# A change to a kernel

A Trainium2 kernel in raw Bass. Each change is traced through the code before it is run; then its result is given, and at the end why.

## The inputs

From the reference program:

~~~python
kernel_name = 'mk_xattn_seq_d2_seqx_r4_de43a6'
~~~

The reference program's inputs, by name, type and shape:

~~~text
x: float32 [16, 128, 256]
ctx_768: float32 [16, 128, 192]
L0_xattn_ln1_w: float32 [256]
L0_xattn_ln1_b: float32 [256]
L0_xattn_ln2_w: float32 [192]
L0_xattn_ln2_b: float32 [192]
L0_xattn_ln3_w: float32 [256]
L0_xattn_ln3_b: float32 [256]
L0_xattn_Wq: float32 [256, 256]
L0_xattn_Wkv: float32 [192, 512]
L0_xattn_Wproj: float32 [256, 256]
L0_xattn_bproj: float32 [256]
L0_xattn_W1: float32 [256, 1024]
L0_xattn_b1: float32 [1024]
L0_xattn_W2: float32 [1024, 256]
L0_xattn_b2: float32 [256]
L1_xattn_norm_w: float32 [256]
L1_xattn_wq: float32 [256, 256]
L1_xattn_wkv: float32 [192, 512]
L1_xattn_wout: float32 [256, 256]
~~~

## The kernel

This version passes the check below. Parts that the changes do not touch are left out, as marked.

~~~python
import concourse.bass as bass
from concourse import mybir
from contextlib import ExitStack
fp32 = mybir.dt.float32
fp32r = mybir.dt.float32r
ALU = mybir.AluOpType
ACT = mybir.ActivationFunctionType
AX = mybir.AxisListType
NB, TOK, C1, C2, H = 16, 128, 256, 192, 16
HD = C1 // H
HID = 4 * C1
KT = C1 // 128
C2B = C2 - 128
NG = 4
GH = H // NG
MH = 128 // HD
VW = HD + 1
HM = HID // 128
NP = NB // 2
EPS = 1e-5
# ... lines 21 to 26 stand in the diff
QUARTERS = 4
def known(n):
    return isinstance(n, int)
def ok(tile):
    return not known(tile) or 0 <= tile < NB
def wait(eng, sem, count):
    if not known(count) or count > 0:
        eng.wait_ge(sem, count)
def upto(tile):
    return min(tile, NB) if known(tile) else tile
def at(step, *numbers):
    for s in numbers:
# ... lines 39 to 44 left out
    at(step, *range(behind, stop))
def build(nc, x, ctx, ln1_w, ln1_b, ln2_w, ln2_b, ln3_w, ln3_b, Wq, Wkv, Wproj, bproj, W1, b1, W2, b2,
          norm_w, wq, wkv, wout, rope, halves, picks, out):
    es = ExitStack()
    with es:
        def sb(name, *shape, dtype=fp32):
            return es.enter_context(nc.sbuf_tensor(name, list(shape), dtype))
        def ps(name):
            return es.enter_context(nc.psum_tensor(name, [128, 512], fp32))
        def sem(name):
            return es.enter_context(nc.semaphore(name))
        ident = sb("ident", 128, 128)
# ... lines 57 to 63 stand in the diff
        qkT_r = sb("qkT_r", 128, RING, 2, 4, TOK, dtype=fp32r)
        masked = sb("masked", 128, RING, 2, 4, 2, TOK, dtype=fp32r)
        pair = masked[:, :, :, 0:KT, :, :]
        vals = sb("vals", 128, 2, H, VW)
        rot_a, rot_b, rot_sq, qk_unit = (sb(n, 128, 512) for n in ("rot_a", "rot_b", "rot_sq", "qk_unit"))
        PT = sb("PT", 128, NG, 512)
        oT = sb("oT", 128, 512)
        on = sb("on", 128, C1)
        onT = sb("onT", 128, KT, TOK)
        row_sums_inv = sb("row_sums_inv", 128, H)
        row_max = sb("row_max", 128, H)
        max_cols = sb("max_cols", 128, 2, QUARTERS, 32)
        maxT = sb("maxT", 128, TOK, dtype=fp32r)
        picks_t = sb("picks_t", 128, GH)
        picks_wide = sb("picks_wide", 128, GH, TOK, dtype=fp32r)
        ln1_rows = sb("ln1_rows", 128, 2, C1)
        ln2_rows = sb("ln2_rows", 128, 2, C2)
        stats = sb("stats", 128, 2, 12)
        wait_carrier = sb("wait_carrier", 128, 1)
        mean_var = sb("mean_var", 128, 2, 4)
# ... lines 84 to 86 left out
        Wkv_s = sb("Wkv_s", 128, 2, 2 * C1)
        wq_s = sb("wq_s", 128, KT, C1)
        wkv_s = sb("wkv_s", 128, 2, 2 * C1)
        Wproj_s = sb("Wproj_s", 128, KT, C1)
        W1_s = sb("W1_s", 128, KT, HID)
        W2_s = sb("W2_s", 128, HM, C1)
        y_out = Wq_s
        wout_s = sb("wout_s", 128, KT, C1)
        wq_r = sb("wq_r", 128, 2, KT, C1, dtype=fp32r)
        wkv_r = sb("wkv_r", 128, 2, 2, 2 * C1, dtype=fp32r)
        wout_r = sb("wout_r", 128, 2, KT, C1, dtype=fp32r)
        inT_r = sb("inT_r", 128, 2, 2, 4, TOK, dtype=fp32r)
        onT_r = sb("onT_r", 128, 2, KT, TOK, dtype=fp32r)
# ... lines 100 to 102 left out
        bproj_row = sb("bproj_row", 128, C1)
        b2_row = sb("b2_row", 128, C1)
        halves_t = sb("halves_t", 128, 2)
        rope_t = sb("rope_t", 128, 2, HD)
        W1_hi, W1_lo = (sb(n, 128, KT, HID, dtype=fp32r) for n in ("W1_hi", "W1_lo"))
        W2_hi, W2_lo = (sb(n, 128, HM, C1, dtype=fp32r) for n in ("W2_hi", "W2_lo"))
        lnT_hi, lnT_lo = (sb(n, 128, KT, 2 * TOK, dtype=fp32r) for n in ("lnT_hi", "lnT_lo"))
        hT_hi, hT_lo = (sb(n, 128, HM, 2 * TOK, dtype=fp32r) for n in ("hT_hi", "hT_lo"))
        hT = W1_s[:, :, :].rearrange("p k (m n) -> p (k m) n", n=2 * TOK)
        mean_sq = sb("mean_sq", 128, 2, 1)
        mean_sq_eps = sb("mean_sq_eps", 128, 2, 1)
        rms_inv = sb("rms_inv", 128, 2, 1)
        x_sq = W2_s[:, HM - 1, :]
        rot = W2_s[:, 0:4, :].rearrange("p (j k) n -> p j (k n)", j=2)
        norm_sq, norm_sq_min, norm_inv = (sb(n, 128, 2, 2 * H) for n in ("norm_sq", "norm_sq_min", "norm_inv"))
        banks_s = es.enter_context(nc.psum_tensor("banks_s", [128, 4, 512], fp32))
        bank_s = [banks_s[:, n, :] for n in range(4)]
        bank_o = ps("bank_o")
# ... lines 121 to 128 stand in the diff
        w1_hi_done, w1_lo_done, w2_hi_done, w2_lo_done = (sem(k) for k in ("w1_hi_done", "w1_lo_done", "w2_hi_done", "w2_lo_done"))
        def att_sems(n):
            names = ("stats_raw", "stats_ready", "var_ready", "rstd_ready", "norm_done", "in_transposed", "inT_ready",
                     "qk_mm", "v_mm", "v_ready", "scores", "exped", "av", "oT_ready", "o_back", "recip", "on_ready", "on_transposed", "onT_ready",
                     "proj_mm", "res_ready", "bias_added")
            return {k: sem(f"{n}_{k}") for k in names}
        A, C = att_sems("a"), att_sems("c")
        a_centred, a_qk_hi, a_qk_lo, a_masked_hi, a_masked_lo = (
            sem(f"a_{k}") for k in ("centred", "qk_hi", "qk_lo", "masked_hi", "masked_lo"))
        a_maxed, a_max_hi, a_max_lo, a_max_turned, a_maxT, a_shifted = (
            sem(f"a_{k}") for k in ("maxed", "max_hi", "max_lo", "max_turned", "maxT", "shifted"))
        c_inT_hi, c_inT_lo, c_onT_lo, wc_hi, wc_lo = (sem(k) for k in ("c_inT_hi", "c_inT_lo", "c_onT_lo", "wc_hi", "wc_lo"))
        c_loaded = [sem(f"c_loaded{j}") for j in range(2)]
        c_stored = [sem(f"c_stored{j}") for j in range(2)]
        c_rope, c_turned, c_rot, c_rot_sq, c_norm_sq, c_norm_min, c_norm_inv, c_unit, c_unit_hi, c_unit_lo = (
            sem(f"c_{k}") for k in ("rope", "turned", "rot", "rot_sq", "norm_sq", "norm_min", "norm_inv", "unit", "unit_hi", "unit_lo"))
        b_stats_raw, b_stats, b_var, b_rstd, b_norm, b_bias, b_T, b_lnT_hi, b_lnT_lo, b_w1, b_gelu, b_hT_hi, b_hT_lo, b_w2, b_x = (
            sem(f"b_{k}") for k in ("stats_raw", "stats", "var", "rstd", "norm", "bias", "T", "lnT_hi", "lnT_lo", "w1", "gelu",
# ... lines 147 to 152 left out
        def each(col, n, width):
            return col.unsqueeze(2).broadcast_to([128, n, width])
        def quad(q):
            return slice(32 * q, 32 * q + 32)
        def by_quad(ap):
            return ap.rearrange("p (q t e) -> p q t e", q=QUARTERS, t=KT)
        def by_tile(ap):
            return ap.rearrange("p (t q e) -> p q t e", q=QUARTERS, t=KT)
        def part(u):
            return slice(2 * u, 2 * u + 2)
        def w1_part(w, u):
            return w[:, u % 2, HID // 2 * (u // 2):HID // 2 * (u // 2 + 1)]
        @block.sync
        def _(sp):
            def load_in(t, j, loaded):
                if loaded is in_loaded:
# ... lines 169 to 192 stand in the diff
                    sp.wait_ge(C["in_transposed"], s + 1)
                    load_in(s + 2, j, c_loaded)
                if ok(s - 7):
# ... lines 196 to 204 stand in the diff
            pipeline(sp, step_c, 0, STEPS_C, peeled=8, behind=NB - 2)
            for j in range(2):
                sp.wait_ge(c_stored[j], NP * LOADED)
        @block.gpsimd
        def _(pool):
            nc.gpsimd.memset(ident[:, :], 0.0).then_inc(ident_ready, 1)
            nc.gpsimd.memset(minus_half[:, :], -0.5).then_inc(const_ready, 1)
            nc.gpsimd.memset(eps_t[:, :], EPS).then_inc(const_ready, 1)
            pool.wait_ge(ident_ready, 1)
            nc.gpsimd.affine_select(out=ident[:, :], in_=ident[:, :], compare_op=ALU.not_equal, fill=1.0, base=0,
                                    pattern=[[-1, 128]], channel_multiplier=1).then_inc(ident_ready, 1)
            nc.gpsimd.memset(vals[:, :, :, :], 1.0).then_inc(ones_ready, 1)
            def inverse_std(t):
                if ok(t):
                    j = t % 2
                    pool.wait_ge(A["stats_ready"], 2 * t + 2)
                    nc.gpsimd.tensor_tensor(var_eps[:, j, :], mean_var[:, j, 1:4:2], eps_t[:, :], ALU.add)\
                        .then_inc(A["var_ready"], 1)
                    pool.wait_ge(A["var_ready"], t + 1)
                    nc.gpsimd.tensor_tensor(rstd[:, j, :], var_eps[:, j, :], minus_half[:, 0:2], ALU.pow)\
                        .then_inc(A["rstd_ready"], 1)
            def residual_bias(t):
# ... lines 227 to 233 stand in the diff
                if ok(t):
                    r = t % RING
                    pool.wait_ge(a_qk_lo, t + 1)
                    wait(pool, a_shifted, t - 2)
                    for half in range(2):
                        ones = halves_t[:, half:half + 1].unsqueeze(2).broadcast_to([128, 4, TOK])
                        nc.gpsimd.tensor_tensor(masked[:, r, 1, :, half, :], qkT_r[:, r, 1, :, :].bitcast(fp32), ones, ALU.mult)\
                            .then_inc(a_masked_lo, 1)
            def step_a(s):
                inverse_std(s)
                residual_bias(s)
# ... lines 245 to 253 stand in the diff
                nc.gpsimd.tensor_tensor(var_eps[:, :, 0], mean_var[:, :, 1], eps_t[:, :], ALU.add).then_inc(b_var, 1)
                pool.wait_ge(b_var, p + 1)
                nc.gpsimd.tensor_tensor(rstd[:, :, 0], var_eps[:, :, 0], minus_half[:, 0:2], ALU.pow).then_inc(b_rstd, 1)
                pool.wait_ge(b_norm, 2 * p + 2)
                for j in range(2):
                    nc.gpsimd.tensor_tensor(tile_of(2 * p + j), tile_of(2 * p + j), b2_row[:, :], ALU.add).then_inc(b_bias, 1)
# ... lines 260 to 266 stand in the diff
            pool.wait_ge(w2_hi_done, 4)
            for u in range(4):
                nc.gpsimd.tensor_tensor(W2_lo[:, part(u), :], W2_s[:, part(u), :], W2_hi[:, part(u), :].bitcast(fp32), ALU.subtract)\
                    .then_inc(w2_lo_done, 1)
            with pool.Fori(0, NP - 2) as i:
                norm_b(i + 2)
            def rms(t, j):
                if ok(t):
                    pool.wait_ge(C["stats_ready"], t + 1)
                    nc.gpsimd.tensor_tensor(mean_sq_eps[:, j, :], mean_sq[:, j, :], eps_t[:, 0:1], ALU.add)\
                        .then_inc(C["var_ready"], 1)
                    pool.wait_ge(C["var_ready"], t + 1)
                    nc.gpsimd.tensor_tensor(rms_inv[:, j, :], mean_sq_eps[:, j, :], minus_half[:, 0:1], ALU.pow)\
                        .then_inc(C["rstd_ready"], 1)
            def head_norms(t, j):
                if ok(t):
                    pool.wait_ge(c_norm_min, t + 1)
                    nc.gpsimd.tensor_tensor(norm_inv[:, j, :], norm_sq_min[:, j, :], minus_half[:, :], ALU.pow)\
                        .then_inc(c_norm_inv, 1)
            def step_c(p, j):
                s = 2 * p + j
                rms(s, j)
                head_norms(s - 2, j)
            pipeline(pool, step_c, 0, STEPS_C, peeled=8)
        @block.scalar
        def _(act):
            for n, v in enumerate((ln1_w, ln1_b)):
                act.dma_start(ln1_rows[:, n, :], v.unsqueeze(0).broadcast_to([128, C1])).then_inc(ln_rows_loaded, LOADED)
# ... lines 295 to 300 stand in the diff
                    wait(act, A["v_mm"], t - 1)
                    nc.scalar.activation(inT[:, t % 2, :, :], bank_t[:, :].rearrange("p (a b) -> p a b", a=4), ACT.Copy)\
                        .then_inc(A["inT_ready"], 1)
            def queries_keys_hi(t):
                if ok(t):
                    act.wait_ge(A["qk_mm"], t + 1)
                    wait(act, a_shifted, t - 2)
                    nc.scalar.activation(qkT_r[:, t % RING, 0, :, :], bank_qk[:, :].rearrange("p (a b) -> p a b", a=4), ACT.Copy)\
                        .then_inc(a_qk_hi, 1)
            def masked_hi(t):
                if ok(t):
                    act.wait_ge(a_qk_hi, t + 1)
                    for half in range(2):
                        nc.scalar.activation(masked[:, t % RING, 0, :, half, :], qkT_r[:, t % RING, 0, :, :].bitcast(fp32),
                                             ACT.Copy, scale=halves_t[:, half:half + 1]).then_inc(a_masked_hi, 1)
# ... lines 316 to 320 left out
            def maxima_T(t):
                if ok(t):
                    act.wait_ge(a_max_turned, t + 1)
                    wait(act, a_shifted, t)
                    nc.scalar.activation(maxT[:, :], bank_qk[:, 0:TOK], ACT.Copy).then_inc(a_maxT, 1)
            def exps_a(t):
                if ok(t):
                    act.wait_ge(a_shifted, t + 1)
                    wait(act, A["av"], t)
                    for h in range(2):
                        nc.scalar.activation(PT[:, 2 * h:2 * h + 2, :], banks_s[:, 2 * h:2 * h + 2, :], ACT.Exp, scale=HD ** -0.5)\
# ... lines 332 to 337 left out
            def on_T(t):
                if ok(t):
                    act.wait_ge(A["on_transposed"], t + 1)
                    wait(act, A["proj_mm"], t)
                    nc.scalar.activation(onT[:, :, :], bank_y[:, 0:C1].rearrange("p (a b) -> p a b", a=KT), ACT.Copy)\
# ... lines 343 to 346 left out
                    act.wait_ge(b_w1, 4 * p)
                nc.scalar.activation(lnT_hi[:, :, :], bank_t[:, :].rearrange("p (a b) -> p a b", a=KT), ACT.Copy)\
                    .then_inc(b_lnT_hi, 1)
            def step_a(s):
                exps_a(s - 4)
                queries_keys_hi(s - 1)
                on_T(s - 5)
                masked_hi(s - 1)
                out_T(s - 4)
                values_a(s - 2)
                maxima_T(s - 3)
# ... lines 358 to 364 stand in the diff
            lnT_b(0, False)
            step_a(NB + 1)
            step_a(NB + 2)
            def gelu_b(p, later, parts=range(4)):
                for u in parts:
                    c = 4 * p + u + 1
                    act.wait_ge(b_w1, c)
                    if later and u == 0:
                        act.wait_ge(b_w2, 2 * p)
                    for k in range(2):
                        m = 2 * u + k
# ... lines 376 to 413 left out
            def units_hi(t, j):
                if ok(t):
                    act.wait_ge(c_turned, t + 1)
                    wait(act, C["scores"], NG * (t - 1))
                    for half in range(2):
                        nc.scalar.activation(pair[:, j, 0, :, half, :], bank_o[:, 0:C1].rearrange("p (a b) -> p a b", a=KT),
                                             ACT.Copy, scale=halves_t[:, half:half + 1]).then_inc(c_unit_hi, 1)
                    nc.scalar.activation(qkT_r[:, j, 0, KT:, :], bank_o[:, C1:].rearrange("p (a b) -> p a b", a=KT), ACT.Copy)\
                        .then_inc(c_unit_hi, 1)
            def exps(t):
                if ok(t):
                    act.wait_ge(C["scores"], NG * t + NG)
                    wait(act, C["av"], t)
                    for h in range(2):
                        nc.scalar.activation(PT[:, 2 * h:2 * h + 2, :], banks_s[:, 2 * h:2 * h + 2, :], ACT.Exp, scale=HD ** 0.5)\
                            .then_inc(C["exped"], 1)
            def out_T_c(t):
                if ok(t):
                    act.wait_ge(C["av"], t + 1)
                    wait(act, C["o_back"], t)
                    nc.scalar.activation(oT[:, :], bank_y[:, :], ACT.Copy).then_inc(C["oT_ready"], 1)
# ... lines 435 to 457 left out
            inputs_hi(1, 1)
            squares(0, 0)
            gelu_b(NP - 1, True, [1])
            mean_square(2, 0)
            gelu_b(NP - 1, True, [2])
            values_c(0, 0)
            gelu_b(NP - 1, True, [3])
            inputs_hi(2, 0)
            squares(1, 1)
            pipeline(act, step_c, 3, STEPS_C, peeled=8)
        @block.tensor
# ... lines 469 to 476 stand in the diff
                                  start=k == 0, stop=k == KT - 1)
                last.then_inc(b1_mm, 1)
            def split_mm(out, a, b):
                for k in range(2):
                    for n, (x, y) in enumerate(HI_LO):
                        last = mm(out, a[:, x, k, :], b[:, y, k, :], start=k == n == 0, stop=k == 1 and n == 2)
                return last
            def inputs_a(t):
                if ok(t):
                    j = t % 2
                    pe.wait_ge(A["norm_done"], 2 * t + 2)
# ... lines 488 to 490 left out
                    for k in range(2):
                        last = nc.tensor.transpose(bank_t[:, 256 + 128 * k:384 + 128 * k], yn[:, j, 128 * k:128 * k + 128], ident[:, :])
                    last.then_inc(A["in_transposed"], 1)
            def queries_keys_a(t):
                if ok(t):
# ... lines 496 to 503 left out
                    for m in range(KT):
                        for k in range(2):
                            last = mm(bank_qk[:, 256 + 128 * m:384 + 128 * m], Wkv_s[:, k, 128 * m:128 * m + 128],
                                      inT[:, j, 2 + k, :], start=k == 0, stop=k == 1)
                    last.then_inc(A["qk_mm"], 1)
            def values_a(t):
                if ok(t):
                    wait(pe, A["v_ready"], t)
                    wait(pe, A["on_ready"], t - 2)
                    for k in range(2):
                        last = mm(bank_o[:, 0:C1], inT[:, t % 2, 2 + k, :], Wkv_s[:, k, C1:], start=k == 0, stop=k == 1)
                    last.then_inc(A["v_mm"], 1)
            def score_terms(t, rows, columns, stop):
                r = t % RING
                for tile in range(KT):
                    for n, (a, b) in enumerate(HI_LO):
                        for g in range(QUARTERS):
                            last = mm(bank_s[g][:, 2 * TOK * tile:2 * TOK * (tile + 1)], qkT_r[quad(g), r, a, rows + tile, :],
# ... lines 522 to 531 left out
            def maxima_a(t):
                if ok(t):
                    pe.wait_ge(a_max_lo, t + 1)
                    pe.wait_ge(a_qk_lo, upto(t + 3))
                    nc.tensor.transpose(bank_qk[:, 0:TOK], max_cols[:, t % 2, :, :].rearrange("p g c -> p (g c)"), ident[:, :])\
                        .then_inc(a_max_turned, 1)
            def shifted_a(t):
                if ok(t):
# ... lines 540 to 543 left out
                    for r in range(GH):
                        for g in range(QUARTERS):
                            last = mm(bank_s[g][:, TOK * r:TOK * (r + 1)], picks_wide[quad(g), r, :], maxT[quad(g), :],
                                      start=False, stop=r == GH - 1)
                    last.then_inc(a_shifted, 1)
            def weighted_a(t):
                if ok(t):
# ... lines 551 to 557 left out
                    for h in range(H):
                        g, block = h % MH // 2, 2 * (h // MH) + h % 2
                        row, col = 32 * (h % GH), 128 * (h // GH)
# ... lines 561 to 571 left out
            def normed_a(t):
                if ok(t):
                    pe.wait_ge(A["on_ready"], t + 1)
                    wait(pe, A["res_ready"], t)
                    for k in range(KT):
                        last = nc.tensor.transpose(bank_y[:, 128 * k:128 * k + 128], on[:, 128 * k:128 * k + 128], ident[:, :])
                    last.then_inc(A["on_transposed"], 1)
            def project_a(t):
                if ok(t):
                    pe.wait_ge(A["onT_ready"], t + 1)
                    for k in range(KT):
                        last = mm(bank_y[:, 0:C1], onT[:, k, :], Wproj_s[:, k, :], start=k == 0, stop=k == KT - 1)
                    last.then_inc(A["proj_mm"], 1)
            def values_out(out, j, g):
                for r in range(GH):
                    last = mm(out[32 * r:32 * r + VW, 128 * g:128 * g + 128], vals[:, j, GH * g + r, :],
# ... lines 588 to 596 left out
            def step_a(s):
                queries_keys_a(s - 1)
                normed_a(s - 5)
                values_a(s - 2)
                scores_a(s - 2)
                weighted_a(s - 4)
                project_a(s - 5)
                maxima_a(s - 3)
                inputs_a(s)
                back_a(s - 4)
                shifted_a(s - 3)
            pe.wait_ge(ident_ready, 2)
            inputs_a(0)
            pe.wait_ge(w_att_loaded, 3 * LOADED)
            pe.wait_ge(w_padded, 1)
            step_a(1)
# ... lines 613 to 623 stand in the diff
            pe.wait_ge(A["oT_ready"], NB - 3)
            turn_b(0)
            step_a(NB + 1)
            step_a(NB + 2)
            def up_b(p, later, parts=range(4)):
                for u in parts:
                    if u == 0:
                        pe.wait_ge(b_lnT_hi, p + 1)
                        pe.wait_ge(b_lnT_lo, p + 1)
                    if later:
                        pe.wait_ge(b_gelu, 4 * p + u - 3)
                    for m in (2 * u, 2 * u + 1):
# ... lines 636 to 640 left out
            def down_b(p, later, both=(range(0, 3), range(3, 4))):
                for parts in both:
                    for j, bank in enumerate((bank_o, bank_y)):
# ... lines 644 to 676 left out
            def inputs_c(t, j, nth):
                if ok(t):
                    pe.wait_ge(C["norm_done"], t + 1)
                    pe.wait_ge(c_loaded[j], LOADED * (nth + 1))
# ... lines 681 to 683 left out
                    for k in range(2):
                        last = nc.tensor.transpose(bank_t[:, 256 + 128 * k:384 + 128 * k], ctx_in[:, j, 128 * k:128 * k + 128], ident[:, :])
                    last.then_inc(C["in_transposed"], 1)
            def queries_keys(t, j):
                if ok(t):
# ... lines 689 to 692 left out
                    split_mm(bank_qk[:, C1:], inT_r[:, j, :, 2:4, :], wkv_r[:, :, :, 0:C1]).then_inc(C["qk_mm"], 1)
            def values_c(t, j):
                if ok(t):
# ... lines 696 to 698 left out
                    split_mm(bank_t[:, 0:C1], inT_r[:, j, :, 2:4, :], wkv_r[:, :, :, C1:]).then_inc(C["v_mm"], 1)
# ... lines 700 to 707 left out
            def scores(t, j):
                if ok(t):
                    pe.wait_ge(c_unit_lo, t + 1)
                    wait(pe, C["exped"], 2 * t)
                    for half in range(KT):
                        for n, (k, q) in enumerate(HI_LO):
                            for g in range(NG):
                                last = mm(bank_s[g][:, 2 * TOK * half:2 * TOK * (half + 1)], qkT_r[quad(g), j, k, KT + half, :],
# ... lines 716 to 718 left out
            def weighted_c(t, j):
                if ok(t):
# ... lines 721 to 723 left out
                    for g in range(NG):
                        last = values_out(bank_y, j, g)
                    last.then_inc(C["av"], 1)
            def back_c(t):
                if ok(t):
                    pe.wait_ge(C["oT_ready"], t + 1)
                    for g in range(NG):
                        last = nc.tensor.transpose(bank_y[:, 128 * g:128 * g + 128], oT[:, 128 * g:128 * g + 128], ident[:, :])
# ... lines 732 to 764 left out
            pe.wait_ge(c_padded, 1)
# ... lines 766 to 771 left out
            inputs_c(2, 0, 1)
            queries_keys(1, 1)
            down_b(NP - 1, True)
            queries_keys(2, 0)
            pe.wait_ge(b_x, NB)
            pe.wait_ge(b_gelu, 4 * NP)
            units_T(0)
            values_c(1, 1)
            inputs_c(3, 1, 1)
            scores(0, 0)
            pipeline(pe, step_c, 4, STEPS_C, peeled=8)
        @block.vector
# ... lines 784 to 800 stand in the diff
                v.scalar_tensor_tensor(w1_part(W1_lo, u), w1_part(W1_s, u), scale, w1_part(W1_hi, u).bitcast(fp32),
                                       ALU.mult, ALU.subtract).then_inc(w1_lo_done, 1)
            def stats_b(p):
                for j in range(2):
                    v.bn_stats(stats[:, j, 0:6], tile_of(2 * p + j)).then_inc(b_stats_raw, 1)
                dve.wait_ge(b_stats_raw, 2 * p + 2)
                v.tensor_copy(wait_carrier[:, :], stats[:, 0, 0:1])
                for j in range(2):
                    v.bn_aggr(mean_var[:, j, 0:2], stats[:, j, 0:6]).then_inc(b_stats, 1)
            def normalise_b(p, later):
                dve.wait_ge(b_stats, 2 * p + 2)
                dve.wait_ge(b_rstd, p + 1)
                if later:
                    dve.wait_ge(b_T, p)
                for j in range(2):
                    v.tensor_scalar(xn[:, j, :], tile_of(2 * p + j), mean_var[:, j, 0:1], rstd[:, j, 0:1],
                                    ALU.subtract, ALU.mult).then_inc(b_norm, 1)
            def split_lnT(p):
                dve.wait_ge(b_lnT_hi, p + 1)
                v.tensor_tensor(lnT_lo[:, :, :], bank_t[:, :].rearrange("p (a b) -> p a b", a=KT), lnT_hi[:, :, :].bitcast(fp32),
                                ALU.subtract).then_inc(b_lnT_lo, 1)
# ... lines 822 to 830 stand in the diff
                    v.bn_aggr(mean_var[:, j, 2:4], stats[:, j, 6:12]).then_inc(A["stats_ready"], 1)
            def normalise(t):
                if ok(t):
                    j = t % 2
                    dve.wait_ge(A["stats_ready"], 2 * t + 2)
# ... lines 836 to 842 stand in the diff
                    v.scalar_tensor_tensor(xn[:, j, :], xn[:, j, :], rstd[:, j, 0:1], ln1_rows[:, 1, :],
                                           ALU.mult, ALU.add).then_inc(A["norm_done"], 1)
                    dve.wait_ge(a_centred, 2 * t + 2)
                    v.scalar_tensor_tensor(yn[:, j, 0:C2], yn[:, j, 0:C2], rstd[:, j, 1:2], ln2_rows[:, 1, :],
                                           ALU.mult, ALU.add).then_inc(A["norm_done"], 1)
            def queries_keys_lo(t):
                if ok(t):
                    r = t % RING
                    dve.wait_ge(a_qk_hi, t + 1)
                    v.tensor_tensor(qkT_r[:, r, 1, :, :], bank_qk[:, :].rearrange("p (a b) -> p a b", a=4),
                                    qkT_r[:, r, 0, :, :].bitcast(fp32), ALU.subtract).then_inc(a_qk_lo, 1)
            def maxima(t):
                if ok(t):
# ... lines 856 to 858 left out
                    for h in range(2):
                        v.tensor_reduce(row_max[:, 8 * h:8 * h + 8],
                                        banks_s[:, 2 * h:2 * h + 2, :].rearrange("p n (r k) -> p (n r) k", k=TOK),
# ... lines 862 to 865 left out
                    v.tensor_copy(max_cols[:, j, :, 0:GH].bitcast(fp32r), by_quarter).then_inc(a_max_hi, 1)
                    dve.wait_ge(a_max_hi, t + 1)
                    v.tensor_tensor(max_cols[:, j, :, GH:2 * GH], by_quarter, max_cols[:, j, :, 0:GH], ALU.subtract)\
                        .then_inc(a_max_lo, 1)
            def heads_a(t):
                if ok(t):
# ... lines 872 to 876 left out
                    v.tensor_tensor(heads(on[:, :]), o[:, :, 0:HD], each(row_sums_inv[:, :], H, HD), ALU.mult)\
                        .then_inc(A["on_ready"], 1)
            def residual_a(t):
                if ok(t):
                    dve.wait_ge(A["proj_mm"], t + 1)
                    dve.wait_ge(A["bias_added"], t + 1)
                    v.tensor_tensor(tile_of(t), tile_of(t), bank_y[:, 0:C1], ALU.add).then_inc(A["res_ready"], 1)
            def step_a(s, stats=statistics, norm=normalise):
                stats(s)
                heads_a(s - 5)
                residual_a(s - 6)
                norm(s)
                queries_keys_lo(s - 1)
                maxima(s - 2)
# ... lines 891 to 899 stand in the diff
            w1_split(0)
            w1_split(1)
            for s in range(5, NB):
                step_a(s)
            dve.wait_ge(A["in_transposed"], NB)
            dve.wait_ge(A["res_ready"], 4)
            stats_b(0)
            heads_a(NB - 5)
            residual_a(NB - 6)
            queries_keys_lo(NB - 1)
            normalise_b(0, False)
# ... lines 911 to 926 left out
            def res_b(p):
                for j, bank in enumerate((bank_o, bank_y)):
# ... lines 929 to 935 left out
                                    ALU.subtract).then_inc(b_hT_lo, 1)
            dve.wait_ge(A["res_ready"], NB)
            split_hT(0)
            split_lnT(1)
            res_b(0)
            def pair_b(n):
                stats_b(n + 1)
                normalise_b(n + 1, True)
                split_hT(n)
                split_lnT(n + 1)
            def split(hi, lo, w, count):
# ... lines 947 to 952 stand in the diff
                v.tensor_scalar(hi, w, scale, None, ALU.mult).then_inc(wc_hi, 1)
                dve.wait_ge(wc_hi, k + 1)
                for t in range(KT):
                    v.scalar_tensor_tensor(lo[:, :, t, :], w[:, :, t, :], scale, hi[:, :, t, :].bitcast(fp32),
                                           ALU.mult, ALU.subtract).then_inc(wc_lo, 1)
            split(wout_r[:, 0], wout_r[:, 1], wout_s[:, :, :], 3)
            with dve.Fori(0, NP - 3) as i:
                pair_b(i + 1)
                res_b(i + 1)
            for k, r in enumerate((128, C2B)):
                split(by_tile(wkv_r[0:r, 0, k, 0:C1]), by_tile(wkv_r[0:r, 1, k, 0:C1]), by_quad(wkv_s[0:r, k, 0:C1]), 4 + 2 * k)
                split(wkv_r[0:r, 0, k, C1:], wkv_r[0:r, 1, k, C1:], wkv_s[0:r, k, C1:], 5 + 2 * k)
            pair_b(NP - 2)
            def normalise_c(t, j):
                if ok(t):
                    dve.wait_ge(C["rstd_ready"], t + 1)
                    wait(dve, C["in_transposed"], t)
                    v.tensor_scalar(xn[:, j, :], tile_of(t), rms_inv[:, j, 0:1], None, ALU.mult).then_inc(C["norm_done"], 1)
# ... lines 971 to 975 left out
            def turns(t):
                if ok(t):
                    dve.wait_ge(C["qk_mm"], t + 1)
                    cos = rope_t[:, 0, :].unsqueeze(1).broadcast_to([128, 2 * H, HD])
                    sin = rope_t[:, 1, :].rearrange("p (s d) -> p s d", s=2).unsqueeze(1).broadcast_to([128, 2 * H, 2, HD // 2])
# ... lines 981 to 994 left out
            def units(t, j):
                if ok(t):
                    dve.wait_ge(c_norm_inv, t + 1)
                    wait(dve, c_turned, t)
                    v.tensor_tensor(heads(qk_unit[:, :], 2 * H), heads(rot[:, j, :], 2 * H),
                                    each(norm_inv[:, j, :], 2 * H, HD), ALU.mult).then_inc(c_unit, 1)
            def units_lo(t, j):
                if ok(t):
                    dve.wait_ge(c_unit_hi, 3 * t + 3)
                    for half in range(2):
                        v.scalar_tensor_tensor(pair[:, j, 1, :, half, :], bank_o[:, 0:C1].rearrange("p (a b) -> p a b", a=KT),
                                               halves_t[:, half:half + 1], pair[:, j, 0, :, half, :].bitcast(fp32),
# ... lines 1007 to 1009 left out
            def heads_out(t):
                if ok(t):
                    o = bank_y[:, :].rearrange("p (h d) -> p h d", h=H)
# ... lines 1013 to 1016 left out
                    v.tensor_tensor(heads(on[:, :]), o[:, :, 0:HD], each(row_sums_inv[:, :], H, HD), ALU.mult)\
# ... lines 1018 to 1023 left out
            def residual_c(t, j, nth):
                if ok(t):
                    dve.wait_ge(C["proj_mm"], t + 1)
                    wait(dve, c_stored[j], LOADED * nth)
# ... lines 1028 to 1063 left out
def kernel(**inputs):
# ... lines 1065 to 1074 left out
    angles = np.einsum('i,j->ij', np.arange(TOK, dtype=np.float32), inv_freq)
    rope = np.stack([np.cos(np.concatenate([angles, angles], -1)),
                     np.concatenate([-np.sin(angles), np.sin(angles)], -1)], 1).astype(np.float32)
    arrays["in_rope"] = rope
    args.append(nc.dram_tensor("in_rope", rope.shape, fp32, kind="ExternalInput").ap())
    halves = np.repeat(np.tile(np.eye(2, dtype=np.float32), (4, 1)), HD, 0)
    arrays["in_halves"] = halves
    args.append(nc.dram_tensor("in_halves", halves.shape, fp32, kind="ExternalInput").ap())
    rows, heads = np.arange(128) % 32, np.arange(GH)
    picks = -((rows[:, None] == heads) | (rows[:, None] == GH + heads)).astype(np.float32)
    arrays["in_picks"] = picks
    args.append(nc.dram_tensor("in_picks", picks.shape, fp32, kind="ExternalInput").ap())
    out = nc.dram_tensor("out_0", (NB, TOK, C1), fp32, kind="ExternalOutput").ap()
# ... lines 1088 to 1090 left out
~~~

## The check

Each version is built for the chip and then run in the instruction-level simulator with its race detector on. The run must end, and the outputs must be finite and agree with the reference within bounds. A version can fail by a data race, a semaphore race, a deadlock, NaN or inf, wrong values, a read of memory that it has not written, or a refusal by the build. The simulator fills memory that was never written with NaN and refuses most reads of bytes that still belong to an earlier tile.

## Change 1, to the kernel above

~~~diff
--- before.py
+++ after.py
@@ -21,6 +21,7 @@
 EPS_L2 = 1e-12
 STEPS_A = NB + 6
 RING = 3
+AHEAD = 4
 STEPS_C = NB + 7
 LOADED = 16
 HI_LO = ((0, 0), (0, 1), (1, 0))
@@ -57,7 +58,7 @@
         eps_t = sb("eps_t", 128, 2)
         minus_half = sb("minus_half", 128, 2 * H)
         x_all = sb("x_all", 128, NB, C1)
-        ctx_in = sb("ctx_in", 128, 2, 2 * 128)
+        ctx_in = sb("ctx_in", 128, AHEAD, 2 * 128)
         xn = sb("xn", 128, 2, C1)
         yn = sb("yn", 128, 2, 2 * 128)
         inT = sb("inT", 128, 2, 4, TOK)
@@ -121,8 +122,10 @@
         bank_y = ps("bank_y")
         bank_t = ps("bank_t")
         bank_qk = ps("bank_qk")
-        in_loaded = [sem(f"in_loaded{j}") for j in range(2)]
+        in_loaded = [sem(f"in_loaded{j}") for j in range(AHEAD)]
         w_att_loaded, w_out_loaded, w_mlp_loaded, w_b1_loaded = sem("w_att"), sem("w_out"), sem("w_mlp"), sem("w_b1")
+        halves_loaded, w1_loaded, bproj_loaded, rope_loaded, act_warm = (
+            sem(k) for k in ("halves", "w1", "bproj", "rope", "act_warm"))
         const_ready, ident_ready, ones_ready, bank_zeroed = (sem(k) for k in ("const", "ident", "ones", "bank_zeroed"))
         a_padded, w_padded, c_padded = sem("a_padded"), sem("w_padded"), sem("c_padded")
         ln_rows_loaded, picks_ready, b1_mm, w_mlp_ready = sem("ln_rows"), sem("picks_ready"), sem("b1_mm"), sem("w_mlp_ready")
@@ -169,24 +172,30 @@
                     sp.dma_start(tile_of(t), x[bass.ds(t, 1)].rearrange("b p c -> p (b c)")).then_inc(loaded[j], LOADED)
                 sp.dma_start(ctx_in[:, j, 0:C2], ctx[bass.ds(t, 1)].rearrange("b p c -> p (b c)")).then_inc(loaded[j], LOADED)
             load_in(0, 0, in_loaded)
-            sp.dma_start(Wkv_s[:, 0, :], Wkv[0:128, :]).then_inc(w_att_loaded, LOADED)
-            sp.dma_start(Wkv_s[0:C2B, 1, :], Wkv[128:C2, :]).then_inc(w_att_loaded, LOADED)
             load_in(1, 1, in_loaded)
-            sp.dma_start(halves_t[:, :], halves).then_inc(w_b1_loaded, LOADED)
-            sp.dma_start(picks_t[:, :], picks).then_inc(w_b1_loaded, LOADED)
-            sp.dma_start(bproj_row[:, :], bproj.unsqueeze(0).broadcast_to([128, C1])).then_inc(w_out_loaded, LOADED)
-            sp.dma_start(Wproj_s[:, :, :], Wproj.rearrange("(t p) n -> p t n", p=128)).then_inc(w_out_loaded, LOADED)
-            sp.dma_start(rope_t[:, :, :], rope).then_inc(w_b1_loaded, LOADED)
+            sp.dma_start(halves_t[:, :], halves).then_inc(halves_loaded, LOADED)
+            sp.dma_start(picks_t[:, :], picks).then_inc(halves_loaded, LOADED)
+            load_in(2, 2, in_loaded)
+            sp.dma_start(bproj_row[:, :], bproj.unsqueeze(0).broadcast_to([128, C1])).then_inc(bproj_loaded, LOADED)
+            load_in(3, 3, in_loaded)
+            sp.dma_start(W1_s[:, :, :], W1.rearrange("(t p) n -> p t n", p=128)).then_inc(w1_loaded, LOADED)
             for n, w in enumerate((ln3_w, ln3_b, norm_w)):
                 sp.dma_start(ln_cols[:, n, :], w.rearrange("(t p) -> p t", p=128), allow_slow_non_contiguous=True).then_inc(w_b1_loaded, LOADED)
             sp.dma_start(b1_cols[:, :], b1.rearrange("(t p) -> p t", p=128), allow_slow_non_contiguous=True).then_inc(w_b1_loaded, LOADED)
-            sp.dma_start(b2_row[:, :], b2.unsqueeze(0).broadcast_to([128, C1])).then_inc(w_out_loaded, LOADED)
-            sp.dma_start(W1_s[:, :, :], W1.rearrange("(t p) n -> p t n", p=128)).then_inc(w_mlp_loaded, LOADED)
-            sp.dma_start(W2_s[:, :, :], W2.rearrange("(t p) n -> p t n", p=128)).then_inc(w_mlp_loaded, LOADED)
-            sp.dma_start(wout_s[:, :, :], wout.rearrange("(t p) n -> p t n", p=128)).then_inc(w_mlp_loaded, LOADED)
-            sp.dma_start(wq_s[:, :, :], wq.rearrange("(t p) n -> p t n", p=128)).then_inc(w_mlp_loaded, LOADED)
-            sp.dma_start(wkv_s[:, 0, :], wkv[0:128, :]).then_inc(w_mlp_loaded, LOADED)
-            sp.dma_start(wkv_s[0:C2B, 1, :], wkv[128:C2, :]).then_inc(w_mlp_loaded, LOADED)
+            for t in range(AHEAD, NB):
+                sp.wait_ge(A["norm_done"], 2 * (t - AHEAD) + 2)
+                load_in(t, t % AHEAD, in_loaded)
+                if t == AHEAD:
+                    sp.dma_start(Wproj_s[:, :, :], Wproj.rearrange("(t p) n -> p t n", p=128)).then_inc(w_out_loaded, LOADED)
+                    sp.dma_start(b2_row[:, :], b2.unsqueeze(0).broadcast_to([128, C1])).then_inc(w_out_loaded, LOADED)
+                elif t == AHEAD + 2:
+                    sp.dma_start(W2_s[:, :, :], W2.rearrange("(t p) n -> p t n", p=128)).then_inc(w_mlp_loaded, LOADED)
+                    sp.dma_start(rope_t[:, :, :], rope).then_inc(rope_loaded, LOADED)
+                elif t == AHEAD + 4:
+                    sp.dma_start(wout_s[:, :, :], wout.rearrange("(t p) n -> p t n", p=128)).then_inc(w_mlp_loaded, LOADED)
+                    sp.dma_start(wq_s[:, :, :], wq.rearrange("(t p) n -> p t n", p=128)).then_inc(w_mlp_loaded, LOADED)
+                    sp.dma_start(wkv_s[:, 0, :], wkv[0:128, :]).then_inc(w_mlp_loaded, LOADED)
+                    sp.dma_start(wkv_s[0:C2B, 1, :], wkv[128:C2, :]).then_inc(w_mlp_loaded, LOADED)
             def step_c(p, j):
                 s = 2 * p + j
                 if ok(s + 2):
@@ -196,9 +205,6 @@
                     sp.wait_ge(C["res_ready"], s - 6)
                     sp.dma_start(out[bass.ds(s - 7, 1)].rearrange("b p c -> p (b c)"), y_out[:, 1 - j, :])\
                         .then_inc(c_stored[1 - j], LOADED)
-            for t in range(2, NB):
-                sp.wait_ge(A["norm_done"], 2 * t - 2)
-                load_in(t, t % 2, in_loaded)
             sp.wait_ge(A["norm_done"], 2 * NB)
             for j in range(2):
                 load_in(j, j, c_loaded)
@@ -227,7 +233,7 @@
                 if ok(t):
                     pool.wait_ge(a_centred, 2 * t + 1)
                     if t == 0:
-                        pool.wait_ge(w_out_loaded, 3 * LOADED)
+                        pool.wait_ge(bproj_loaded, LOADED)
                     nc.gpsimd.tensor_tensor(tile_of(t), tile_of(t), bproj_row[:, :], ALU.add)\
                         .then_inc(A["bias_added"], 1)
             def masked_lo(t):
@@ -245,9 +251,12 @@
                 masked_lo(s - 1)
             pool.wait_ge(const_ready, 2)
             inverse_std(0)
-            pool.wait_ge(w_b1_loaded, 7 * LOADED)
+            inverse_std(1)
+            pool.wait_ge(halves_loaded, 2 * LOADED)
             residual_bias(0)
-            for s in range(1, NB + 1):
+            residual_bias(1)
+            masked_lo(0)
+            for s in range(2, NB + 1):
                 step_a(s)
             def norm_b(p):
                 pool.wait_ge(b_stats, 2 * p + 2)
@@ -260,7 +269,7 @@
             norm_b(0)
             pool.wait_ge(b_bias, 2)
             norm_b(1)
-            pool.wait_ge(w_mlp_loaded, 6 * LOADED)
+            pool.wait_ge(w_mlp_loaded, 5 * LOADED)
             pool.wait_ge(b_bias, 4)
             for u in range(4):
                 nc.gpsimd.tensor_copy(W2_hi[:, part(u), :], W2_s[:, part(u), :]).then_inc(w2_hi_done, 1)
@@ -295,6 +304,10 @@
             for n, v in enumerate((ln2_w, ln2_b)):
                 act.dma_start(ln2_rows[:, n, :], v.unsqueeze(0).broadcast_to([128, C2])).then_inc(ln_rows_loaded, LOADED)
             act.dma_start(Wq_s[:, :, :], Wq.rearrange("(t p) n -> p t n", p=128)).then_inc(w_att_loaded, LOADED)
+            act.dma_start(Wkv_s[:, 0, :], Wkv[0:128, :]).then_inc(w_att_loaded, LOADED)
+            act.dma_start(Wkv_s[0:C2B, 1, :], Wkv[128:C2, :]).then_inc(w_att_loaded, LOADED)
+            act.wait_ge(const_ready, 2)
+            nc.scalar.activation(wait_carrier[:, :], minus_half[:, 0:1], ACT.Exp).then_inc(act_warm, 1)
             def inputs_T(t):
                 if ok(t):
                     act.wait_ge(A["in_transposed"], t + 1)
@@ -358,7 +371,7 @@
                 inputs_T(s)
             act.wait_ge(ones_ready, 1)
             inputs_T(0)
-            act.wait_ge(w_b1_loaded, 7 * LOADED)
+            act.wait_ge(halves_loaded, 2 * LOADED)
             for s in range(1, NB):
                 step_a(s)
             step_a(NB)
@@ -469,8 +482,8 @@
         def _(pe):
             mm = nc.tensor.matmul
             def mlp_bias():
-                pe.wait_ge(w_mlp_loaded, 6 * LOADED)
-                pe.wait_ge(w_b1_loaded, 7 * LOADED)
+                pe.wait_ge(w1_loaded, LOADED)
+                pe.wait_ge(w_b1_loaded, 4 * LOADED)
                 for m in range(HM):
                     for k in range(KT):
                         last = mm(bank_y[:, m:m + 1], W1_s[:, k, 128 * m:128 * m + 128], ln_cols[:, 1, k:k + 1],
@@ -613,11 +626,11 @@
             pe.wait_ge(picks_ready, 1)
             step_a(2)
             step_a(3)
-            step_a(4)
             pe.wait_ge(bank_zeroed, 1)
             mlp_bias()
+            step_a(4)
             pe.wait_ge(w_mlp_ready, 1)
-            pe.wait_ge(w_out_loaded, 3 * LOADED)
+            pe.wait_ge(w_out_loaded, 2 * LOADED)
             for s in range(5, NB):
                 step_a(s)
             step_a(NB)
@@ -784,17 +797,15 @@
         def _(dve):
             v = nc.vector
             v.memset(yn[:, :, C2:], 0.0).then_inc(a_padded, 1)
+            v.memset(max_cols[:, :, :, :], 0.0).then_inc(a_padded, 1)
+            v.memset(Wkv_s[C2B:, 1, :], 0.0).then_inc(w_padded, 1)
+            v.memset(bank_y[:, :], 0.0).then_inc(bank_zeroed, 1)
             v.memset(ctx_in[:, :, C2:], 0.0).then_inc(c_padded, 1)
-            def other_fills():
-                v.memset(Wkv_s[C2B:, 1, :], 0.0).then_inc(w_padded, 1)
-                v.memset(max_cols[:, :, :, :], 0.0).then_inc(a_padded, 1)
-                v.memset(bank_y[:, :], 0.0).then_inc(bank_zeroed, 1)
-                v.memset(wkv_r[C2B:, :, 1, :].bitcast(fp32), 0.0).then_inc(c_padded, 1)
-                dve.wait_ge(w_b1_loaded, 7 * LOADED)
-                v.tensor_copy(picks_wide[:, :, :], each(picks_t[:, :], GH, TOK)).then_inc(picks_ready, 1)
+            v.memset(wkv_r[C2B:, :, 1, :].bitcast(fp32), 0.0).then_inc(c_padded, 1)
             def w1_split(u):
                 if u == 0:
-                    dve.wait_ge(w_mlp_loaded, 6 * LOADED)
+                    dve.wait_ge(w1_loaded, LOADED)
+                    dve.wait_ge(w_b1_loaded, 4 * LOADED)
                 scale = ln_cols[:, 0, u % 2:u % 2 + 1]
                 v.tensor_scalar(w1_part(W1_hi, u), w1_part(W1_s, u), scale, None, ALU.mult).then_inc(w1_hi_done, 1)
                 dve.wait_ge(w1_hi_done, u + 1)
@@ -822,9 +833,9 @@
             def statistics(t):
                 if ok(t):
                     j = t % 2
-                    dve.wait_ge(in_loaded[j], 2 * LOADED * (t // 2 + 1))
+                    dve.wait_ge(in_loaded[t % AHEAD], 2 * LOADED * (t // AHEAD + 1))
                     v.bn_stats(stats[:, j, 0:6], tile_of(t)).then_inc(A["stats_raw"], 1)
-                    v.bn_stats(stats[:, j, 6:12], ctx_in[:, j, 0:C2]).then_inc(A["stats_raw"], 1)
+                    v.bn_stats(stats[:, j, 6:12], ctx_in[:, t % AHEAD, 0:C2]).then_inc(A["stats_raw"], 1)
                     dve.wait_ge(A["stats_raw"], 2 * t + 1)
                     v.bn_aggr(mean_var[:, j, 0:2], stats[:, j, 0:6]).then_inc(A["stats_ready"], 1)
                     dve.wait_ge(A["stats_raw"], 2 * t + 2)
@@ -836,7 +847,7 @@
                     wait(dve, A["in_transposed"], t - 1)
                     v.scalar_tensor_tensor(xn[:, j, :], tile_of(t), mean_var[:, j, 0:1], ln1_rows[:, 0, :],
                                            ALU.subtract, ALU.mult).then_inc(a_centred, 1)
-                    v.scalar_tensor_tensor(yn[:, j, 0:C2], ctx_in[:, j, 0:C2], mean_var[:, j, 2:3], ln2_rows[:, 0, :],
+                    v.scalar_tensor_tensor(yn[:, j, 0:C2], ctx_in[:, t % AHEAD, 0:C2], mean_var[:, j, 2:3], ln2_rows[:, 0, :],
                                            ALU.subtract, ALU.mult).then_inc(a_centred, 1)
                     dve.wait_ge(A["rstd_ready"], t + 1)
                     dve.wait_ge(a_centred, 2 * t + 1)
@@ -891,9 +902,13 @@
             statistics(0)
             dve.wait_ge(ln_rows_loaded, 4 * LOADED)
             normalise(0)
-            other_fills()
+            statistics(1)
+            normalise(1)
+            dve.wait_ge(halves_loaded, 2 * LOADED)
+            v.tensor_copy(picks_wide[:, :, :], each(picks_t[:, :], GH, TOK)).then_inc(picks_ready, 1)
             dve.wait_ge(a_padded, 2)
-            for s in range(1, 5):
+            queries_keys_lo(0)
+            for s in range(2, 5):
                 step_a(s)
             dve.wait_ge(b1_mm, 1)
             v.tensor_tensor(b1_all[:, :], bank_y[:, 0:HM], b1_cols[:, :], ALU.add).then_inc(w_mlp_ready, 1)
@@ -947,6 +962,8 @@
                 v.tensor_copy(hi, w).then_inc(wc_hi, 1)
                 dve.wait_ge(wc_hi, count)
                 v.tensor_tensor(lo, w, hi.bitcast(fp32), ALU.subtract).then_inc(wc_lo, 1)
+            dve.wait_ge(w_mlp_loaded, 5 * LOADED)
+            dve.wait_ge(rope_loaded, LOADED)
             for k in range(KT):
                 scale = ln_cols[:, 2, k:k + 1]
                 hi, lo, w = by_tile(wq_r[:, 0, k, :]), by_tile(wq_r[:, 1, k, :]), by_quad(wq_s[:, k, :])
~~~

### Trace

1. Hunks in order.
- `AHEAD = 4`; `ctx_in` goes from 2 to 4 slots; `in_loaded` from 2 to 4 semaphores; five new semaphores.
- SP: `halves_loaded`, `bproj_loaded`, `w1_loaded`, `rope_loaded` take over some increments; the tile loads and late weights move into a loop `for t in range(AHEAD, NB)`.
- Pool: waits on `bproj_loaded`, `halves_loaded`; step 1 is written out; `w_mlp_loaded` is waited at 5.
- ACT: loads `Wkv_s`, runs an Exp into `wait_carrier`, waits on `halves_loaded`.
- PE: `mlp_bias()` moves before `step_a(4)`; new counts.
- DVE: fills move to the front, step 1 is written out, statistics and centring use slot `t % AHEAD`, and waits appear in `w1_split` and before the `wq` splits.

2. Space. `ctx_in` grows by 2*256*4 = 2048 bytes. Printed tensors in fp32 elements per partition: ident to inT 7330; qkT_r and masked 9216 (16546); vals, rot group, PT 4640 (21186); oT through picks_wide 1956 (23142); ln rows, stats, carrier, mean_var 929 (24071); Wkv_s, wq_s, wkv_s, Wproj_s 3072; W1_s, W2_s 4096; wout_s 512; the three `_r` weights and inT_r 6144; onT_r 512; bproj, b2, halves, rope 546; W1/W2 hi and lo 8192; lnT 1024; hT 4096; mean and norm groups 198. That is 52463, or 209852 bytes. The six left-out declarations include `Wq_s` (512) and small ones (`rstd`, `var_eps`, `ln_cols`, `b1_cols`, `b1_all`); about 542 elements bring it to about 212020 bytes. The Trainium skill on SBUF gives about 208 KiB, about 212,800 bytes, usable. Rounding the ten small tensors that are not a multiple of 32 bytes adds about 200. It fits by roughly 600 bytes, as far as the left-out lines can be inferred.

3. `ctx_in` slots. Trip t=4: `sp.wait_ge(A["norm_done"], 2)`, then slot 0 is overwritten. Could tile 0 still be read? `norm_done` = 2 follows `a_centred` >= 2, and the last reader of `ctx_in[:, 0, 0:C2]` is the second centring. Closed. Trip t=9: wait 12, tile 5 done, slot 1. Last trip t=15: wait 24, tile 11, slot 3. Each `t - AHEAD` shares the slot, so every trip closes.

4. `in_loaded` counts. Tile 0 waits 32 on semaphore 0; tile 4 waits 64; tile 15 waits 2*16*4 = 128 on semaphore 3, which receives tiles 3, 7, 11, 15, two DMAs each. Can two loads be in flight on one semaphore? Load t+4 is issued only after `norm_done` for t, later than the DVE wait for t. Every wait is a full count, which the DMA page requires.

5. Phase C reuse: after `norm_done` 2*NB, `load_in(j, j, c_loaded)` writes slots 0 and 1; all readers finished. The pad columns come from `v.memset(ctx_in[:, :, C2:], 0.0)`, disjoint from the DMA columns, and `c_padded` keeps its order (ctx_in, then wkv_r). Likewise `a_padded` counts yn first, max_cols second.

6. Split load counts. `halves_loaded`: 2 DMAs, waited at 2 by Pool, ACT and DVE. `w_b1_loaded`: three ln columns plus b1, waited at 4. `w1_loaded`, `bproj_loaded`, `rope_loaded`: one each. `w_out_loaded`: Wproj and b2, waited at 2. `w_mlp_loaded`: W2, wout, wq and two wkv, waited at 5. `w_att_loaded`: Wq and two Wkv, all on ACT, waited at 3. None can be met by a partial set.

7. Does Pool still know that `b2_row` landed? The old wait of 3 on `w_out_loaded` is gone from Pool. `norm_b(0)` adds `b2_row` after `b_norm` 2. DVE reaches that after `dve.wait_ge(A["res_ready"], 4)`, which rests on `proj_mm`, and PE projected only after `pe.wait_ge(w_out_loaded, 2 * LOADED)`. The chain covers it.

8. Other moved reads. `rope_t` and the wq/wkv/wout splits sit behind the two new DVE waits. `ln_cols` in `w1_split` has its own wait of 4. `b1_cols` is read after `b1_mm`, itself after PE's wait of 4. `halves_t` in DVE `units_lo` follows `halves_loaded`. `W2_s` on Pool follows 5. All have a writer first.

9. Early DVE and Pool step 1. The old `step_a(1)` was statistics(1), normalise(1), `queries_keys_lo(0)`, rest out of range. The new sequence has all three. normalise(1) waits `rstd_ready` 2; Pool runs `inverse_std(1)` before any load wait, after `stats_ready` 4 from statistics(1). `residual_bias(1)` needs `a_centred` 3, supplied by normalise(1). `masked_lo(0)` waits `a_qk_lo` 1. No cycle, and loops restart at 2 on both.

10. Deadlock through SP? W1, ln columns and b1 are issued before the loop, so `mlp_bias` never needs a loop trip. Wproj and b2 come at t=4 after `norm_done` 2. PE waits for them only before step 5. The t=8 weights need `norm_done` 10, tile 4, reached in DVE's step 4; its `in_transposed` 3 needs PE's step 2 only. Pool and DVE wait for `w_mlp_loaded` only after phase A. DVE's wait for `b1_mm` follows its step 4, which needs PE's step 4; PE runs that after `mlp_bias` without waiting on DVE's bias add. No cycle.

11. `mlp_bias` now precedes PE's `step_a(4)`, while DVE reads `bank_y[:, 0:HM]` after its own step 4. Does PE's step 4 write `bank_y`? `normed_a(-1)` and `project_a(-1)` are out of range. `weighted_a(0)` and `back_a(0)` have their bank lines left out. The printed order helps: in step s `weighted_a(s-4)` stands between `normed_a(s-5)` and `project_a(s-5)`, both in `bank_y`, and ACT's `on_T(s-5)` precedes `out_T(s-4)`; sharing `bank_y` would let `project_a` overwrite what `out_T` reads. The `oT_ready` wait of NB-3 before `turn_b(0)`, whose result ACT reads in `bank_t`, points to `bank_t`.

12. `back_a(s-4)` follows `project_a(s-5)` in `bank_y`, yet DVE runs `heads_a` before the matching `residual_a`; `values_a` into `bank_o` waits on `on_ready` t-2. That places back_a in `bank_o`. The first later `bank_y` write is `normed_a(0)` in step 5, behind `w_mlp_ready`. The suspicion closes by inference.

13. The `bank_y` memset now comes before `statistics(0)`, with `bank_zeroed` still waited before the first `bank_y` matmul. The `Wkv_s[C2B:, 1, :]` memset is disjoint from the DMA to partitions 0:64.

14. New Exp: it reads `minus_half[:, 0:1]` after `const_ready` 2, when both memsets are complete; SBUF fp32 to SBUF is legal on ScalarE. `wait_carrier` is also written by DVE in `stats_b(0)`. Could the two collide? DVE has waited on `a_qk_hi`, incremented by later ACT instructions, and the Trainium skill calls the ScalarE queue strict FIFO. Ordered. `act_warm` is never waited, which harms nothing.

15. Weighing. No definite fault appears. The riskiest changed access is DVE's read of `bank_y[:, 0:HM]` beside PE's step 4, closed by `pe.wait_ge(w_mlp_ready, 1)` before step 5 together with the inferred banks of `weighted_a` and `back_a`. The riskiest new write, the SP load into `ctx_in[:, t % AHEAD]`, closes on `sp.wait_ge(A["norm_done"], 2 * (t - AHEAD) + 2)`. The thin SBUF margin is the other residual risk. The forecast is a pass.

Verdict before the run: it passes the check (chance of passing: 86 in 100).

### Result

The version passed the check. It also gave the right result on a Trainium2 chip.

## Why change 1 passed

A near version failed with a semaphore race:

~~~text
SemaphoreRace: SP (I-71) increments semaphore 105:w_out from 16 to 32 and is not ordered after Pool (I-222)'s wait for it >= 16, which can be met by SP (I-60) (incremented it to 16) and also by this update: on hardware the wait may pass after either.
~~~

From that version to this one (the hunks that bear on the fault; 2 others are left out):

~~~diff
--- before.py
+++ after.py
@@ -125,5 +125,6 @@
         in_loaded = [sem(f"in_loaded{j}") for j in range(AHEAD)]
         w_att_loaded, w_out_loaded, w_mlp_loaded, w_b1_loaded = sem("w_att"), sem("w_out"), sem("w_mlp"), sem("w_b1")
-        halves_loaded, w1_loaded, act_warm = sem("halves"), sem("w1"), sem("act_warm")
+        halves_loaded, w1_loaded, bproj_loaded, rope_loaded, act_warm = (
+            sem(k) for k in ("halves", "w1", "bproj", "rope", "act_warm"))
         const_ready, ident_ready, ones_ready, bank_zeroed = (sem(k) for k in ("const", "ident", "ones", "bank_zeroed"))
         a_padded, w_padded, c_padded = sem("a_padded"), sem("w_padded"), sem("c_padded")
@@ -176,5 +177,5 @@
             sp.dma_start(picks_t[:, :], picks).then_inc(halves_loaded, LOADED)
             load_in(2, 2, in_loaded)
-            sp.dma_start(bproj_row[:, :], bproj.unsqueeze(0).broadcast_to([128, C1])).then_inc(w_out_loaded, LOADED)
+            sp.dma_start(bproj_row[:, :], bproj.unsqueeze(0).broadcast_to([128, C1])).then_inc(bproj_loaded, LOADED)
             load_in(3, 3, in_loaded)
             sp.dma_start(W1_s[:, :, :], W1.rearrange("(t p) n -> p t n", p=128)).then_inc(w1_loaded, LOADED)
@@ -233,5 +234,5 @@
                     pool.wait_ge(a_centred, 2 * t + 1)
                     if t == 0:
-                        pool.wait_ge(w_out_loaded, LOADED)
+                        pool.wait_ge(bproj_loaded, LOADED)
                     nc.gpsimd.tensor_tensor(tile_of(t), tile_of(t), bproj_row[:, :], ALU.add)\
                         .then_inc(A["bias_added"], 1)
@@ -630,5 +631,5 @@
             step_a(4)
             pe.wait_ge(w_mlp_ready, 1)
-            pe.wait_ge(w_out_loaded, 3 * LOADED)
+            pe.wait_ge(w_out_loaded, 2 * LOADED)
             for s in range(5, NB):
                 step_a(s)
~~~

The place most easily broken is the regrouping of load semaphores while some loads move behind `norm_done`. Pool's first `residual_bias` needs only `bproj_row`, but `Wproj_s` and `b2_row` now load in trip t=4.

In the near version all three loads incremented `w_out_loaded`, and Pool waited for `LOADED`. The message says that SP's increment from 16 to 32 is not ordered after Pool's wait for 16. I-60 is likely the `bproj_row` load and I-71 the `Wproj_s` load. SP's gate in trip t=4 is `norm_done` 2. That needs `inverse_std(0)`, which Pool issues before its wait, so the gate proves nothing about the wait.

Here `pool.wait_ge(bproj_loaded, LOADED)` has one load behind it. PE's `pe.wait_ge(w_out_loaded, 2 * LOADED)` takes both remaining loads, the full count.

The deciding rule comes from the message: a wait must not be one that an unordered later update can also meet. The DMA skill page gives the chip's reason: two DMAs in flight on one semaphore can fill a count before the first has landed. Whether the near version goes wrong on a chip is not run.

`in_loaded` also waits at partial totals, but `sp.wait_ge(A["norm_done"], 2 * (t - AHEAD) + 2)` puts each slot's next load after DVE's wait for the previous one.

The trace in hindsight. The forecast was right. Step 6 decided it: it counts one load for `bproj_loaded`, two for `w_out_loaded` and five for `w_mlp_loaded`, each waited in full. Step 4 closes the partial totals of `in_loaded`, with 32, 64 and 128 correct. The printed space sum, 52463 elements or 209852 bytes, recounts the same. Step 2's total of about 212020 bytes rested on left-out declarations; the build settles that it fits. Steps 11 and 12 inferred the banks of `weighted_a` and `back_a` from left-out lines; the pass shows no fault there but does not confirm those banks. Step 15 ranked that `bank_y` read as riskiest, while the near version broke on the semaphore grouping.

To carry over. When loads that share a semaphore are split between early and gated issue, check each wait below the full total: the next increment must be ordered after that wait or after the increments that the wait counts, or the early load needs its own semaphore.
